# A change to a kernel

A Trainium2 kernel in raw Bass. Each change is traced through the code before it is run; then its result is given, and at the end why.

## The inputs

The reference program's inputs, by name, type and shape:

~~~text
x: float32 [625, 1024]
src: int32 [10625]
dst: int32 [10625]
edge_type_8: int32 [10625]
edge_weight: float32 [10625]
L0_gnn_W: float32 [1024, 1024]
L0_mix_Wq: float32 [1024, 1024]
L0_mix_Wk: float32 [1024, 1024]
L0_mix_Wv: float32 [1024, 1024]
L0_mix_proj: float32 [1024, 256]
L0_ffn_router_w: float32 [1024, 16]
L0_ffn_router_b: float32 [16]
L0_ffn_w_gate: float32 [16, 1024, 1408]
L0_ffn_w_up: float32 [16, 1024, 1408]
L0_ffn_w_down: float32 [16, 1408, 1024]
L0_ffn_sw_gate: float32 [1024, 1408]
L0_ffn_sw_up: float32 [1024, 1408]
L0_ffn_sw_down: float32 [1408, 1024]
L1_gnn_weight: float32 [8, 1024, 1024]
L1_gnn_root: float32 [1024, 1024]
L1_gnn_bias: float32 [1024]
L1_gnn_w_gate: float32 [2048, 1024]
L1_gnn_b_gate: float32 [1024]
L1_mix_Wqkv: float32 [1024, 3072]
L1_mix_bqkv: float32 [3072]
L1_mix_Wout: float32 [1024, 1024]
L1_mix_bout: float32 [1024]
L1_mix_omega: float32 [64, 256]
L1_ffn_w_router: float32 [1024, 8]
L1_ffn_w1: float32 [8, 1024, 64]
L1_ffn_w3: float32 [8, 1024, 64]
L1_ffn_w2: float32 [8, 64, 1024]
L1_ffn_ws1: float32 [1024, 64]
L1_ffn_ws3: float32 [1024, 64]
L1_ffn_ws2: float32 [64, 1024]
~~~

## The kernel

This version passes the check below. Parts that the changes do not touch are left out, as marked.

~~~python
import concourse.bass as bass
from concourse import mybir
ALU = mybir.AluOpType
ACT = mybir.ActivationFunctionType
F32 = mybir.dt.float32
F32R = mybir.dt.float32r
BF16 = mybir.dt.bfloat16
# ... lines 8 to 13 stand in the diff
KD = D // 128
EC = 85
NCH, NBK = 123, 40
NG, GC = 32, 3
NW = NG * GC
E0, C0, F0 = 16, 98, 1408
FB = F0 // 128
NF1 = 5
EPS = 1e-5
SLAB = 212800
UPS = ((0, 512), (512, 1024), (1024, F0))
class Sig:
    def __init__(self, nc, name, step=1):
        self.name, self.sem, self.step, self.n, self.at = name, nc.alloc_semaphore(name), step, 0, {}
    def up(self, *keys):
        self.n += self.step
        for k in keys:
            self.at[k] = self.n
        return self.sem, self.step
class Quiet:
    def matmul(self, *a, **k):
        return self
    transpose = activation = tensor_copy = tensor_tensor = tensor_scalar = scalar_tensor_tensor = matmul
    tensor_tensor_scan = tensor_reduce = reciprocal = memset = bn_stats = bn_aggr = max = max_index = matmul
    dma_start = indirect_dma_start = reg_load = nop = wait_ge = then_inc = matmul
    def snap(self, *a, **k):
# ... lines 40 to 43 left out
    def wait_ge(self, sig, *key):
        v = sig.n if not key else sig.at.get(key[0], 0) if self.counting else sig.at[key[0]]
        if v > self.had.get(sig.name, 0):
            self.e.wait_ge(sig.sem, v)
            self.had[sig.name] = v
class Banks:
# ... lines 50 to 56 left out
    def count(self):
        n = [0] * 8
        for key, got in self.group.items():
            for i, b in enumerate(got):
# ... lines 61 to 64 left out
    def take(self, key, n=1, wide=1):
        got, at = [], self.next
# ... lines 67 to 74 left out
        assert len(got) == n, key
        self.next = at
        self.need[key] = [[self.last[b + j] for j in range(wide) if self.last[b + j]] for b in got]
        for i, b in enumerate(got):
# ... lines 79 to 82 left out
    def before(self, key, i=None):
# ... lines 84 to 91 left out
    def one(self, b, rows=128, a=0, n=512):
        return self.ps[0:rows, b, a:a + n]
    def two(self, b, rows=slice(0, 128)):
        return self.ps[rows, b:b + 2, 0:H]
    def halves(self, b, rows=128):
        return [self.one(b, rows, 0, H), self.one(b + 1, rows, 0, H)]
def shares(k):
    return [(0, 112), (112, TP)] if k == TP else [(0, k)]
# ... lines 100 to 102 left out
class Weights:
# ... lines 104 to 107 left out
        self.all.append(Chunk(key, src, n, region, **how))
    def place(self, raws, rings):
        for r in range(3):
            mine = [c for c in self.all if c.region == r]
            was, held, slot = {}, {}, 0
            for i, c in enumerate(mine):
                c.raw = raws[r][i % len(raws[r])]
                c.raw_over, was[c.raw] = was.get(c.raw), c
                c.at = self.m[c.raw][:, 0:c.n]
                if c.keep:
                    c.hi, c.lo, c.over, c.slot = *c.keep, None, None
                    continue
                c.slot = rings[r][slot % len(rings[r])]
                slot += 1
                c.over, held[c.slot] = held.get(c.slot), c
                c.hi, c.lo = self.m[c.slot + "_h"][:, 0:c.n], self.m[c.slot + "_l"][:, 0:c.n]
        self.rings = rings
    def due(self, key, done):
        i = self.of[key]
        r = self.all[i].region
        end = min(i + len(self.rings[r]), len(self.all))
        while self.all[end - 1].region != r:
            end -= 1
        return self.all[done:end]
class Memory:
    def __init__(self, nc, size):
# ... lines 134 to 140 stand in the diff
def mm3(e, outs, L, Rs, start, stop):
    k = len(outs)
    for part, (l, rp) in enumerate(((L[0], 0), (L[0], 1), (L[1], 0))):
        for i in range(k):
            ins = mm(e, outs[i], l, Rs[i][rp], start and part == 0, stop and part == 2)
    return ins
def tt(e, out, x, y, op):
    return e.tensor_tensor(out, x, y, op)
def ts(e, out, x, s1, s2, op0, op1=None):
    return e.tensor_scalar(out, x, s1, s2, op0) if op1 is None else e.tensor_scalar(out, x, s1, s2, op0, op1)
def stt(e, out, x, s, y, op0, op1):
    return e.scalar_tensor_tensor(out=out, in0=x, scalar=s, in1=y, op0=op0, op1=op1)
def lo_of(e, lo, src, hi):
    return e.tensor_tensor(lo, src, hi.bitcast(F32), ALU.subtract)
def rows(ap, k):
    return ap.rearrange("p (t d) -> p t d", t=k)
def two(ap):
    return ap.rearrange("p (i n) -> p i n", i=2)
def W2(a, lo, hi, half):
    return a[lo * 128:hi * 128, half * 512:(half + 1) * 512].rearrange("(k p) c -> p k c", p=128)
class Program:
    def __init__(self, nc, a, out):
        self.nc, self.a, self.out = nc, a, out
        self.memory(nc)
        m = self.m
# ... lines 166 to 172 stand in the diff
        self.sigs = {}
        self.units = []
        self.width = {f0: 3 if f0 + 3 == FB else 2 for f0 in range(0, FB - 1, 2)}
        for f0, n in self.width.items():
            for f in range(f0, f0 + n):
                self.units += [("gate", f0, f), ("up", f0, f)]
            self.units += [("down", f0, h) for h in range(2)]
        self.x = m["x"][0:TP, :]
        self.ident, self.iota = m["cst"][:, 0:128], m["cst"][:, 128:128 + NT]
        self.weights()
        self.regs = [nc.alloc_register(mybir.EngineType.DVE, f"adj{i}") for i in range(8)]
        self.slots = [nc.alloc_register(mybir.EngineType.SP, f"slot{i}") for i in range(4)]
    def memory(self, nc):
        M = Memory(nc, SLAB)
        o = 0
        self.oR1 = o; o += 2 * 5120 * 4
        self.oR2 = o; o += 2 * 5024 * 4 + 64
        self.oR3 = o; o += 40352
        self.oX = o; o += 5120 * 4
        self.oU = o; o += 5120 * 4
        self.oW = o; o += 2 * 8192 + 3 * 4096
        self.oS = o
        m = self.m = {}
        def at(name, off, n, dt=F32):
            m[name] = M.at(name, off, n, dt)
        def pair(name, off, n):
            at(name + "_h", off, n, F32R)
            at(name + "_l", off + (n * 4 + 31) // 32 * 32, n, F32R)
        R1, R2, R3, U, W = self.oR1, self.oR2, self.oR3, self.oU, self.oW
# ... lines 202 to 213 left out
        for i in range(5):
            at(f"lnx{i}", R3 + 16384 + i * 4096, 1024)
        at("lnt0", R3 + 32160, 1024)
        at("lnt1", R3 + 36256, 1024)
        pair("proj", U, 2048)
        pair("xk", R3, 2048)
        pair("g", R3, 2048)
        pair("gq", U, 2048)
        pair("kv0", R3, 2048)
        pair("kf", R3 + 16384, 1280)
        pair("qf", R3 + 26624, 1256)
        at("hx0", R3 + 36672, 320)
        at("hx1", R3 + 37952, 320)
        at("Aw", R2, T * NT)
        pair("A", R3 + 15168, 3140)
        pair("aw", R2 + 12576, 3140)
        for i in range(5):
            at(f"od{i}", U + i * 2528, NT, F32R)
        for i in range(4):
            for j, n in enumerate(("lc", "lh", "ll")):
                at(f"{n}{i}", U + 12640 + (3 * i + j) * 512, 128, F32R)
        at("wsoh", R2, T * EC, BF16)
        at("wssc", R2 + 864, T * EC, BF16)
        at("wsmk", R2 + 1728, T * EC, BF16)
        at("wst", R2 + 2592, T * EC)
        at("soh", U, NBK * EC, BF16)
# ... lines 240 to 252 stand in the diff
        pair("xe0", R3, KD * C0)
        pair("xe1", R3 + 6272, KD * C0)
        pair("heT", R3 + 12544, FB * C0)
        at("eg", R3 + 21184, F0)
        at("eh", R3 + 26816, F0)
        at("sg", R3 + 32448, NT)
        at("hf", R3 + 34976, NT)
        at("rlt0", R3, NT)
        for i in range(2):
            at(f"eo{i}", U + i * 4096, 1024)
        pair("hid", U + 8192, 2 * NT)
        at("hid2_h", R1 + 37888, NT, F32R)
        at("hid2_l", R3 + 37504, NT, F32R)
        for i in range(7):
            at(f"yg{i}", R3 + i * 4096, 1024)
        for i, n in enumerate(("zk", "zq")):
            pair(n, U + i * 10048, 2 * NT)
        pair("kp0", R3, 1280)
        pair("qp0", R3 + 10240, 1256)
        pair("va", R3 + 20320, 1280)
        pair("kw0", R3 + 30560, 256)
        at("et0", R3 + 32608, 1280)
        at("rt", R3 + 37728, 640)
        at("oT", R1, 8 * NT)
        pair("kp1", R1 + 20096, 1280)
        pair("qp1", R1 + 30336, 1256)
        for k in range(KD):
            o = (U if k < 4 else R3) + (k % 4) * 5056
# ... lines 281 to 288 left out
        pair("TG", R3, 5024)
        pair("gT", R3, NF1 * NT)
        pair("cwT", R3 + 25152, NT)
        at("sel", R3 + 30208, NF1 * 128, F32R)
# ... lines 293 to 315 left out
        at("seb", B, NCH * 4)
        at("bias", B + 1984, NCH)
        at("same", B + 2496, NCH + 1)
        at("brows", B + 3008, NCH, I32)
        at("bslot", B + 3520, NCH)
# ... lines 321 to 324 left out
        at("none", B, NCH * 4)
        at("se", B, NW * 4)
        pair("sw", B + 1984, NW)
        at("off", B + 2752, NG, I32)
        at("n32", B + 2880, NBK, I32)
        at("widx", B + 3040, EC, I32)
        at("dg", B + 3392, NCH + 1, F32R)
        at("idx", B + 4000, EC, I32)
# ... lines 333 to 336 left out
        small("bkr", NCH + 1)
        at("ei", R2 + 27776, 3 * EC, I32)
# ... lines 339 to 343 left out
        assert S1 + 1024 <= o[0]
# ... lines 345 to 359 left out
        small("sgi", T * 2, I32)
        small("sdi", T * 2, I32)
        small("m5", T)
        self.small_end = o[0]
        assert o[0] <= SLAB, o[0]
    def s(self, name):
        if name not in self.sigs:
            self.sigs[name] = Sig(self.nc, name)
        return self.sigs[name]
    def landed(self, name):
        name = "landed_" + name
        if name not in self.sigs:
            self.sigs[name] = Sig(self.nc, name, 16)
        return self.sigs[name]
    def weights(self):
        a, m = self.a, self.m
        W = self.W = Weights(m)
# ... lines 377 to 520 left out
    def sync(self, e):
# ... lines 522 to 524 left out
        for i, n in enumerate(("src", "dst", "edge_type_8")):
# ... lines 526 to 530 left out
        for c in self.W.all:
            if c.key == ("Wk", 3):
                for i, j in shares(TP):
                    e.dma_start(rows(self.x, T)[i:j], a["x"].rearrange("(t p) d -> p t d", p=TP)[i:j]).then_inc(*self.landed("x").up(0))
# ... lines 535 to 549 left out
        for h in range(2):
            q.wait_ge(*self.ps.done(("w2", h), T - 1))
            for i, j in shares(TP):
                c = slice(h * 512, (h + 1) * 512)
                e.dma_start(ov[i:j, :, c], rows(self.x, T)[i:j, :, c]).then_inc(*self.landed(f"out{h}").up(0))
# ... lines 555 to 610 left out
    def t_nat(self, q, name, h, nk, lhs, ready=None, more=(), slot=None):
        group = (name, *more, h)
        if slot:
            was = self.ps.group[(name, *more, 0)]
            self.ps.held, self.ps.next = set(range(8)) - set(was), was[0]
# ... lines 616 to 638 left out
    def v_add_x1(self, q, group, h, t):
# ... lines 640 to 642 left out
        tt(q.e, self.x[:, c], self.ps.one(self.ps.group[group][t], TP), self.x[:, c], ALU.add).then_inc(*self.ps.out(group, t))
# ... lines 644 to 678 left out
    def t_count(self, q, name, nb, scan):
        e, m, ps = q.e, self.m, self.ps
        tot = scan[0:TP, EC - 1:nb * EC:EC]
        b, = ps.take(("counts", name), 1)
        for emptied in ps.before(("counts", name)):
# ... lines 684 to 687 left out
    def t_chunk_ends(self, q):
# ... lines 689 to 694 left out
        mm(e, ps.one(b, 128, 0, NCH + 1), m["ones"][0:NCH, :], m["dg"][0:NCH, :], True, True).then_inc(*self.s("sort_sums").up("chunks"))
# ... lines 696 to 715 left out
    def v_features(self, q):
        e, m, S = q.e, self.m, self.s("sorted")
# ... lines 718 to 748 left out
        off, at = m["off"][0:1, :], m["o2"][0:1, 0:NG]
# ... lines 750 to 754 left out
        ts(e, off, at, float(NT), None, ALU.mult).then_inc(*S.up("off"))
# ... lines 756 to 763 left out
    def v_rank(self, q, name, nb, bucket, soh, ssc, smk):
        e, m, S = q.e, self.m, self.s("sorted")
        q.wait_ge(S)
        tt(e, m[soh][0:TP, :].rearrange("p (b c) -> p b c", b=nb), self.iota[0:TP, 0:nb].unsqueeze(2).to_broadcast([TP, nb, EC]),
# ... lines 768 to 770 left out
    def v_ends(self, q, name, nb, size):
        e, m, ps, S = q.e, self.m, self.ps, self.s("sorted")
        nch, end, base, n32 = m["lg"][0:TP, 0:nb], m["lg"][0:TP, NBK:NBK + nb], m["pr"][0:TP, 0:nb], m["n32"][0:TP, 0:nb]
        one = m["o1"][0:TP, 0:nb]
        group = ("counts", name)
# ... lines 776 to 778 left out
        ts(e, nch, ps.one(b, TP, 64, nb), 1.0, 1.0 / size, ALU.max, ALU.mult).then_inc(*S.up())
        q.wait_ge(S)
        ts(e, n32, nch, 0.5 - 0.5 / size, None, ALU.add).then_inc(*S.up())
# ... lines 782 to 786 left out
        tt(e, nch, end, nch, ALU.subtract).then_inc(*S.up())
        q.wait_ge(S)
        ts(e, nch, nch, float(size), -1.0, ALU.mult, ALU.add).then_inc(*S.up())
        q.wait_ge(S)
        tt(e, base, ps.one(b, TP, 0, nb), nch, ALU.add).then_inc(*ps.out(group))
        q.wait_ge(*ps.done(group))
        return end, base
    def v_positions(self, q, name, a, b, base, pos):
        e, m, S = q.e, self.m, self.s("sorted")
# ... lines 796 to 799 left out
        tt(e, st, of(ssc), base[:, a:b].unsqueeze(2).to_broadcast([TP, b - a, EC]), ALU.add).then_inc(*S.up())
        q.wait_ge(S)
        tt(e, st, st, of(soh), ALU.mult).then_inc(*S.up())
# ... lines 803 to 805 left out
        e, S = q.e, self.s("sorted")
# ... lines 807 to 817 left out
    def v_sort(self, q, step):
        e, m, S = q.e, self.m, self.s("sorted")
        typf, bk, blk = (m[n][0:TP, :] for n in ("typf", "bk", "blk"))
        if step == 0:
# ... lines 822 to 824 left out
            e.memset(m["smk"][0:TP, 0:NBK * EC:EC], 0.0).then_inc(*S.up())
            stt(e, bk, typf, float(T), blk, ALU.mult, ALU.add).then_inc(*S.up())
            self.v_rank(q, "related", NBK, bk, "soh", "ssc", "smk")
        if step == 1:
            self.ends = self.v_ends(q, "related", NBK, 128)
        if step == 2:
            self.v_positions(q, "related", 0, NBK // 2, self.ends[1], bk)
        if step == 3:
            self.v_positions(q, "related", NBK // 2, NBK, self.ends[1], blk)
            q.wait_ge(S)
            tt(e, bk, bk, blk, ALU.add).then_inc(*S.up())
            self.v_index(q, bk, blk, NCH, m["idx"], "idx")
        if step == 4:
            cl = m["o2"][0:NCH, 0:NBK]
            q.wait_ge(self.landed("bcol"), 0)
            ts(e, cl, m["lg"][0:NCH, NBK:2 * NBK], m["bcol"][0:NCH, 33:34], None, ALU.is_le).then_inc(*S.up())
            q.wait_ge(S)
            e.tensor_reduce(m["m5"][0:NCH, 0:1], cl, AX, ALU.add).then_inc(*S.up())
            q.wait_ge(S)
            ts(e, m["dg"][0:NCH, :], self.ident[0:NCH, 0:NCH + 1], m["m5"][0:NCH, 0:1], None, ALU.mult).then_inc(*S.up("chunk ends"))
        if step == 5:
            q.wait_ge(self.s("sort_sums"), "chunks")
            e.tensor_copy(m["bkr"], self.ps.one(self.ps.group["chunks"][0], 128, 0, NCH + 1)).then_inc(*self.ps.out("chunks"))
    def p_sort(self, q):
# ... lines 849 to 861 left out
        for c in range(EC):
            to = bass.IndirectOffsetOnAxis(ap=m["widx"][0:TP, c:c + 1].bitcast(U32), axis=0)
            e.indirect_dma_start(self.d_wedges, to, m["dat"][0:TP, 4 * c:4 * c + 4], None).then_inc(*self.landed("weighted_edges").up(c))
        q.wait_ge(self.landed("weighted_edges"), EC - 1)
        e.dma_start(m["se"], wedges).then_inc(*self.landed("sorted_edges").up(0))
    def p_scatter(self, q, part):
        q.wait_ge(self.s("sorted"), "idx")
        for c in range(part * 10, min(part * 10 + 10, EC)):
            to = bass.IndirectOffsetOnAxis(ap=self.m["idx"][0:TP, c:c + 1].bitcast(U32), axis=0)
            q.e.indirect_dma_start(self.d_edges, to, self.m["dat"][0:TP, 4 * c:4 * c + 4], None).then_inc(*self.landed("edges").up(c))
# ... lines 872 to 896 left out
    def a_norm(self, q, L, t):
        q.wait_ge(self.s("normalized"), (L, t))
        q.e.activation(rows(self.m["nat_h"][0:TP, :], T)[:, t, :], self.layernorm_of(L)[0][t], ACT.Copy).then_inc(*self.s("norm_high").up((L, t)))
# ... lines 900 to 915 left out
    def v_layernorm(self, q, L):
        e, m, ps = q.e, self.m, self.ps
        buf, keep = self.layernorm_of(L)
        S = self.s("deviation")
        x = rows(self.x, T)
# ... lines 921 to 932 left out
        tt(e, r1, r2, r2, ALU.mult).then_inc(*S.up())
        q.wait_ge(S)
        tt(e, r1, r1, r0, ALU.mult).then_inc(*S.up())
# ... lines 936 to 938 left out
        tt(e, rs, r2, r1, ALU.mult).then_inc(*S.up())
        nh, nl = rows(m["nat_h"][0:TP, :], T), rows(m["nat_l"][0:TP, :], T)
# ... lines 941 to 943 left out
        e.memset(Th[:, :, N:NT].bitcast(I32), 0)
        e.memset(Tl[:, :, N:NT].bitcast(I32), 0)
        def norm(t):
# ... lines 947 to 951 left out
            ts(e, buf[t], x[:, t, :], m["mv"][0:TP, 2 * t:2 * t + 1], rs[:, t:t + 1], ALU.subtract, ALU.mult).then_inc(*self.s("normalized").up((L, t)))
        def norm_low(t):
            q.wait_ge(self.s("norm_high"), (L, t))
            lo_of(e, nl[:, t, :], buf[t], nh[:, t, :]).then_inc(*self.s("norm_low").up((L, t)))
# ... lines 956 to 986 left out
    def t_mix0(self, q):
        e, m, ps = q.e, self.m, self.ps
        S = self.s("mix0_sums")
# ... lines 990 to 1005 left out
        for k in range(KD):
# ... lines 1007 to 1009 left out
            for t in range(T):
                c = slice(t * D + k * 128, t * D + (k + 1) * 128)
                R = [(m["kf_h"][0:TP, t * 256:(t + 1) * 256], m["kf_l"][0:TP, t * 256:(t + 1) * 256])]
                ins = mm3(e, [ps.one(b, 128, 0, 256)], (m["nat_h"][0:TP, c], m["nat_l"][0:TP, c]), R, t == 0, t == T - 1)
# ... lines 1014 to 1022 left out
        self.t_count(q, "related", NBK, m["ssc"])
# ... lines 1024 to 1094 left out
    def spread(self, h, t):
        c = slice(t * D + h * 512, t * D + (h + 1) * 512)
        return self.m["nat_h"][0:TP, c], self.m["nat_l"][0:TP, c]
# ... lines 1098 to 1169 left out
    def t_adjacency(self, q):
        e, m, ps = q.e, self.m, self.ps
        for g in range(NG):
            outs = self.t_pair(q, ("weight", g))
            for c in range(g * GC, (g + 1) * GC):
                od = m[f"od{c % 5}"]
                q.wait_ge(self.s("targets"), c)
                for j, n in enumerate(("lh", "ll")):
# ... lines 1178 to 1199 left out
    def v_adjacency(self, q):
        e, m, ps, regs = q.e, self.m, self.ps, self.regs
        for g in range(NG):
            for c in range(g * GC + 5, min(g * GC + 8, NW)):
                self.v_targets(q, c)
            if g % 8 == 0:
                q.wait_ge(self.s("sorted"), "off")
                e.reg_load(regs, m["off"][0:1, g:g + 8])
# ... lines 1208 to 1213 left out
            o = two(m["Aw"][0:TP, bass.ds(v, NT)])
            tt(e, o, ps.two(ps.group["weight", g][0], slice(0, TP)), o, ALU.add).then_inc(*ps.out(("weight", g)))
# ... lines 1216 to 1243 left out
    def v_spread(self, q):
# ... lines 1245 to 1248 left out
        for t in range(T):
            for h in range(2):
# ... lines 1251 to 1253 left out
                tt(e, self.x[:, c], ps.one(ps.group["agg", t][h], TP), self.x[:, c], ALU.add).then_inc(*ps.out(("agg", t), h))
# ... lines 1255 to 1303 left out
    def v_route(self, q, R, step):
        e, m, ps, S = q.e, self.m, self.ps, self.s("routed")
# ... lines 1306 to 1322 left out
        if step == 2:
# ... lines 1324 to 1327 left out
            tt(e, lg, lg, wide(m5), ALU.subtract).then_inc(*S.up((R, "shifted")))
        if step == 3:
# ... lines 1330 to 1334 left out
            tt(e, pr, pr, wide(m5), ALU.mult).then_inc(*S.up())
# ... lines 1336 to 1341 left out
        if step == 4:
# ... lines 1343 to 1346 left out
            for k, n in enumerate(("o1", "o2")):
                o = m[n][0:TP, 0:T * ne].rearrange("p (t e) -> p t e", t=T)
                tt(e, o, iot, i8f[:, :, k:k + 1].to_broadcast([TP, T, ne]), ALU.is_equal).then_inc(*S.up((R, "best")))
# ... lines 1350 to 1357 left out
    def v_chosen(self, q):
        e, m, S = q.e, self.m, self.s("routed")
# ... lines 1360 to 1368 left out
        tt(e, v2, v8[:, :, 0:2], m5.unsqueeze(2).to_broadcast([TP, T, 2]), ALU.mult).then_inc(*S.up())
        tt(e, m["cb"][0:TP, :], m["o1"][0:TP, :], m["o2"][0:TP, :], ALU.add).then_inc(*S.up((0, "chosen")))
    def v_places(self, q, step):
        e, m, ps, S = q.e, self.m, self.ps, self.s("routed")
        pf, wi, sd, sg, sdp = (m[n][0:TP, :] for n in ("pos", "wi", "sd", "sg_", "sdp"))
        r3 = lambda z: z.rearrange("p (t k) -> p t k", t=T)
        if step == 6:
            q1, pos = m["q1"][0:TP, :], r3(pf)
            q.wait_ge(self.s("place_sums"), 0)
            for k, n in enumerate(("o1", "o2")):
                q.wait_ge(S)
                tt(e, q1, ps.one(ps.group["places"][0], TP, 0, 80), m[n][0:TP, :], ALU.mult).then_inc(*ps.out("places", 0, k))
                q.wait_ge(*ps.done("places", 0, k))
                e.tensor_reduce(pos[:, :, k], q1.rearrange("p (t e) -> p t e", t=T), AX, ALU.add).then_inc(*S.up())
        if step == 7:
# ... lines 1384 to 1391 left out
            tt(e, sd, sg, sdp, ALU.subtract).then_inc(*S.up())
            q.wait_ge(S)
            tt(e, sd, sd, wi, ALU.mult).then_inc(*S.up())
            q.wait_ge(S)
            tt(e, sd, sd, sdp, ALU.add).then_inc(*S.up())
            q.wait_ge(S)
            e.tensor_copy(m["sdi"][0:TP, :], sd).then_inc(*S.up("to"))
# ... lines 1399 to 1403 left out
            tt(e, m["vs"][0:TP, :], m["vs"][0:TP, :], wi, ALU.mult).then_inc(*S.up("share"))
        if step > 7:
# ... lines 1406 to 1409 left out
            tt(e, self.x[:, c], self.x[:, c], m["xn"][0:TP, c], ALU.add).then_inc(*self.s("x_plus_xn").up(t))
# ... lines 1411 to 1441 left out
    def v_unit(self, q, i):
# ... lines 1443 to 1446 left out
        elif kind == "up":
# ... lines 1448 to 1453 left out
            tt(e, two(m["hf"]), ps.two(ps.group["swu", z][0]), two(m["sg"]), ALU.mult).then_inc(*ps.out(("swu", z)))
# ... lines 1455 to 1504 left out
    def t_up(self, q, n, x):
# ... lines 1506 to 1511 left out
        for k in range(KD):
            hi, lo = self.t_chunk(q, (n, x, k))
            L = tuple(self.m[f"xe{x % 2}_{j}"][:, k * C0:(k + 1) * C0] for j in "hl")
            ins = mm3(q.e, [ps.one(bs[i], C0, 0, b - a) for i, (a, b) in enumerate(UPS)], L, [(hi[:, a:b], lo[:, a:b]) for a, b in UPS],
# ... lines 1516 to 1540 left out
    def a_experts(self, q):
# ... lines 1542 to 1554 left out
        for x in range(E0 + 1):
            if x < E0:
                for k in range(KD):
                    self.a_high(q, ("wg", x, k))
                for i, (a, b) in enumerate(UPS):
# ... lines 1560 to 1672 left out
    def v_product(self, q, x, i):
# ... lines 1674 to 1679 left out
        tt(q.e, m["eh"][0:C0, a:b], ps.one(ps.group["wu", x][i], C0, 0, b - a), m["eg"][0:C0, a:b], ALU.mult).then_inc(*ps.out(("wu", x), i))
# ... lines 1681 to 1690 left out
    def p_experts(self, q):
        e, m = q.e, self.m
        q.wait_ge(self.s("routed"), "to")
        q.wait_ge(self.landed("no_tokens"), 0)
        for i in range(2 * T):
            q.wait_ge(self.s("normalized"), (1, i // 2))
            to = bass.IndirectOffsetOnAxis(ap=m["sdi"][0:TP, i:i + 1].bitcast(U32), axis=0)
            e.indirect_dma_start(self.ei[:, :], to, m["xn"][0:TP, (i // 2) * D:(i // 2 + 1) * D], None).then_inc(*self.landed("placed").up(i))
# ... lines 1699 to 1711 left out
        for i in range(2 * T):
            if i > 6:
                q.wait_ge(self.s("combined"), i - 7)
            of = bass.IndirectOffsetOnAxis(ap=m["sgi"][0:TP, i:i + 1].bitcast(U32), axis=0)
            e.indirect_dma_start(m[f"yg{i % 7}"][0:TP, :], None, self.eo[:, :], of).then_inc(*self.landed(f"gathered{i % 7}").up(i))
    def p_keep(self, q):
        e, m, ps = q.e, self.m, self.ps
        for i, (n, b) in enumerate((("nh", "nat_h"), ("nl", "nat_l"), ("th", "T_h"), ("tl", "T_l"))):
# ... lines 1720 to 1726 left out
            for f, g in shares(k):
                e.dma_start(self.d[n][f:g, 0:r], m[b][f:g, 0:r].bitcast(F32)).then_inc(*self.landed("kept_norm").up(i))
    def om(self, s, a, b):
        return tuple(self.m["om_" + j][:, s * 256 + a:s * 256 + b] for j in "hl")
    def blocks(self):
        keys = [("Wout", h, i) for h in range(2) for i in range(4)] + [("root", o) for o in range(KD)]
        n = 0
        for b, key in enumerate(keys):
            size = 10 if b < 8 else 8
            yield b, key, [c for c in range(n - 8, n + size - 8) if 0 <= c < NCH]
            n += size
    def tally_halves(self, c):
        ps = self.ps
        if c + 8 < 80:
            return [(i, slice(i * H, (i + 1) * H), ps.one(ps.group["tally", c][i], 128, 0, H)) for i in range(2)]
        return [(0, slice(0, NT), ps.two(ps.group["tally", c][0]))]
    def t_tally(self, q, slot):
        m, ps = self.m, self.ps
        c = slot - 8
        if not 0 <= c < NCH:
            return
        if slot < 80:
            bs = ps.take(("tally", c), 2)
        else:
            b, = ps.take(("tally", c), 1, 2)
            bs = [b, b + 1]
        for emptied in ps.before(("tally", c)):
            q.wait_ge(*emptied)
        q.wait_ge(self.s("chunk_sources"), c)
        q.wait_ge(self.s("chunk_signs"), c)
        for h in range(2):
            ins = mm(q.e, ps.one(bs[h], 128, 0, H), m[f"blc{c % 5}"], m[f"bod{c % 8}"][:, h * H:(h + 1) * H], True, True)
        ins.then_inc(*self.s("tallied").up(c))
    def a_signs(self, q, chunks):
        m = self.m
        for c in chunks:
            q.wait_ge(self.s("chunk_bias"), 0)
            if c > 7:
                q.wait_ge(self.s("tallied"), c - 8)
# ... lines 1766 to 1775 stand in the diff
                for j, _, _ in self.tally_halves(c - 1):
                    q.wait_ge(*ps.done(("tally", c - 1), j))
                ins = stt(q.e, shape(acc[:, cut]), shape(was[:, cut]), m["same"][:, c:c + 1], src, ALU.mult, ALU.add)
            else:
                q.wait_ge(self.s("attended"), 7)
                ins = q.e.tensor_copy(acc[:, cut], src)
            ins.then_inc(*ps.out(("tally", c), i))
    def v_slots(self, q):
        e, m, S = q.e, self.m, self.s("slots")
        bkr, nxt = m["bkr"][:, 0:NCH], m["bkr"][:, 1:NCH + 1]
        same, slot = m["same"], m["bslot"]
        q.wait_ge(self.s("feature_low"), ("q", 7, 1))
        e.memset(same[:, 0:1], 0.0).then_inc(*S.up())
        tt(e, same[:, 1:NCH + 1], bkr, nxt, ALU.is_equal).then_inc(*S.up())
        stt(e, slot, self.iota[:, 0:NCH], float(NBK + 1), bkr, ALU.add, ALU.subtract).then_inc(*S.up())
        q.wait_ge(S)
        tt(e, slot, slot, same[:, 1:NCH + 1], ALU.mult).then_inc(*S.up())
        q.wait_ge(S)
        tt(e, slot, slot, bkr, ALU.add).then_inc(*S.up())
        q.wait_ge(S)
        ts(e, m["brows"], slot, 128.0, None, ALU.mult).then_inc(*S.up("rows"))
        q.wait_ge(self.landed("chunks_again"), 0)
        ts(e, m["bias"], m["seb"].rearrange("p (c f) -> p c f", f=4)[:, :, 1], -1.0, -0.5, ALU.mult, ALU.add).then_inc(*self.s("chunk_bias").up(0))
    def p_tallies(self, q):
        e, m = q.e, self.m
        seb = m["seb"].rearrange("p (c f) -> p c f", f=4)
        q.wait_ge(self.s("feature_low"), ("q", 7, 1))
        q.wait_ge(self.landed("edges"), EC - 1)
        e.dma_start(m["seb"], self.d_edges.rearrange("(p c) f -> p (c f)", p=128)).then_inc(*self.landed("chunks_again").up(0))
        q.wait_ge(self.landed("chunks_again"), 0)
        for c in range(NCH):
            if c > 4:
                q.wait_ge(self.s("tallied"), c - 5)
# ... lines 1809 to 1815 stand in the diff
            q.wait_ge(self.s("high"), c.key)
            lo_of(q.e, c.lo, c.at, c.hi).then_inc(*self.s("low_by_gpsimd").up(c.key))
    def s_store_tallies(self, q, chunks):
        e, m = q.e, self.m
        for c in chunks:
            q.wait_ge(self.s("slots"), "rows")
            e.reg_load(self.slots[c % 4], m["brows"][0:1, c:c + 1])
# ... lines 1823 to 1829 stand in the diff
        q.wait_ge(*self.T_ready(2))
        self.t_trn(q, ("qkv", 8))
        self.t_trn(q, ("qkv", 0))
        for p in range(8):
            self.t_keys(q, p, 0)
            self.t_queries(q, p, 0)
            if p:
                self.t_attend(q, p - 1, 1)
            self.t_trn(q, ("qkv", 16 + p))
            self.t_keys(q, p, 1)
            bs = ps.take(("v", p), 2)
            for emptied in ps.before(("v", p)):
                q.wait_ge(*emptied)
            q.wait_ge(*ps.done(("qkv", 16 + p)))
            vf = m["oT"][:, 7 * NT:8 * NT]
            for t in range(T):
                ins = e.transpose(ps.one(bs[t // 4], TP, (t % 4) * 128, 128), vf[:, t * TP:(t + 1) * TP], self.ident)
            ins.then_inc(*self.s("turned_values").up(p))
            if p < 7:
                self.t_trn(q, ("qkv", 9 + p))
            self.t_queries(q, p, 1)
            self.t_values(q, p, 0)
            if p < 7:
                self.t_trn(q, ("qkv", 1 + p))
            self.t_turn_values(q, p, 0)
            self.t_values(q, p, 1)
# ... lines 1856 to 1859 left out
        self.t_nat(q, "Wout", 0, KD, oh, lambda k: (self.s("out_low"), k), slot=0)
        self.t_nat(q, "Wout", 1, KD, oh, slot=40)
    def t_keys(self, q, p, s):
# ... lines 1863 to 1871 left out
        ins.then_inc(*self.s("attention_sums").up(key))
    def t_queries(self, q, p, s):
# ... lines 1874 to 1882 left out
        ins.then_inc(*self.s("attention_sums").up(key))
    def t_values(self, q, p, s):
# ... lines 1885 to 1896 left out
        ins.then_inc(*self.s("attention_sums").up(key))
    def t_turn_values(self, q, p, s):
# ... lines 1899 to 1906 left out
        ins.then_inc(*self.s("attention_sums").up(key))
    def t_attend(self, q, p, s):
# ... lines 1909 to 1917 left out
        ins.then_inc(*self.s("attention_sums").up(key))
# ... lines 1919 to 1928 left out
    def a_feature(self, q, kind, p, s):
        e, m, ps = q.e, self.m, self.ps
        dst, cut, et = self.feature_of(kind, p, s)
        q.wait_ge(self.s("attention_sums"), (kind, p, s))
        q.wait_ge(self.s("z_low") if s == 0 else self.s("feature_low"), ("z" + kind, p) if s == 0 else (kind, p, 0))
        if p:
            q.wait_ge(self.s("attention_sums"), ("kv" if kind == "k" else "out", p - 1, s))
        elif s:
            q.wait_ge(self.landed("kept_norm"), 3)
        for i, (c, src) in enumerate(self.pieces(kind, p, s)):
# ... lines 1939 to 1943 left out
        dst, cut, et = self.feature_of(kind, p, s)
# ... lines 1945 to 1966 left out
    def v_z(self, q, nm, p):
# ... lines 1968 to 1971 left out
        if p:
            q.wait_ge(self.s("attention_sums"), (nm[1], p - 1, 1))
# ... lines 1974 to 1977 left out
    def a_attention(self, q):
# ... lines 1979 to 1985 left out
        for p in range(8):
# ... lines 1987 to 1995 left out
            else:
                q.wait_ge(self.landed("kept_norm"), 3)
            e.activation(two(vf), ps.two(ps.group["qkv", 16 + p][0]), ACT.Identity, bias=m["bcol"][:, 40 + p:41 + p]).then_inc(*ps.out(("qkv", 16 + p)))
            self.a_feature(q, "k", p, 1)
            for i in range(2):
                hi, _, src = self.va(p, i)
                q.wait_ge(self.s("turned_values"), p)
                if p:
                    q.wait_ge(self.s("attention_sums"), ("kv", p - 1, 1))
# ... lines 2005 to 2030 left out
    def a_part(self, q, k):
        q.wait_ge(self.s("attended"), 6 if k < 4 else 7)
        q.wait_ge(self.s("attention_sums"), ("q", 7, 1) if k < 4 else ("out", 7, 1))
        q.e.activation(self.m[f"oh{k}"], self.m["oT"][:, k * NT:(k + 1) * NT], ACT.Copy).then_inc(*self.s("out_high").up(k))
    def v_part(self, q, k):
        q.wait_ge(self.s("out_high"), k)
        lo_of(q.e, self.m[f"ol{k}"], self.m["oT"][:, k * NT:(k + 1) * NT], self.m[f"oh{k}"]).then_inc(*self.s("out_low").up(k))
    def a_kvf(self, q, p, s):
        q.wait_ge(self.s("attention_sums"), ("kv", p, s))
        if p:
            q.wait_ge(self.s("attention_sums"), ("kw", p - 1, s))
        q.e.activation(self.m[f"kvf{s}"], self.ps.one(self.ps.group["kv", p, s][0], 128, 0, 256), ACT.Copy).then_inc(*self.ps.out(("kv", p, s)))
    def a_kw(self, q, p, s):
        q.wait_ge(self.s("attention_sums"), ("kw", p, s))
        if p:
            q.wait_ge(self.s("attention_sums"), ("out", p - 1, s))
# ... lines 2047 to 2050 left out
    def a_out(self, q, p, s):
        num = (slice(0, 64), slice(64, 128))[s]
        q.wait_ge(self.s("attention_sums"), ("out", p, s))
        q.wait_ge(self.landed("kept_norm"), 3)
        q.e.activation(two(self.m["oT"][num, p * NT:(p + 1) * NT]), self.ps.two(self.ps.group["out", p, s][0], num), ACT.Copy).then_inc(*self.ps.out(("out", p, s), 0, "num"))
    def v_out(self, q, p, s):
        num, den = ((slice(0, 64), slice(64, 128)), (slice(64, 128), slice(0, 64)))[s]
        rt = two(self.m["rt"][:, 0:NT])
        q.wait_ge(self.s("attention_sums"), ("out", p, s))
# ... lines 2060 to 2062 left out
    def v_tail(self, q, p):
# ... lines 2064 to 2071 left out
        tt(q.e, o, o, rt, ALU.mult).then_inc(*self.s("attended").up(p))
    def v_attention(self, q):
# ... lines 2074 to 2076 left out
        for i, (j, v) in enumerate((("h", 1.0), ("l", 0.0))):
# ... lines 2078 to 2130 left out
            ins = mm3(q.e, outs, (hi[:, c], lo[:, c]), self.Tk(k), k == 0, k == KD - 1)
        ins.then_inc(*self.s("product").up(key))
    def counts(self, r):
        return self.m["A_" + "hl"[r % 2]]
    def t_count_in(self, q, r):
        m = self.m
        outs = self.t_pair(q, ("in", r))
        q.wait_ge(self.s("ones_again"), 0)
        for s in range(T):
            q.wait_ge(self.s("counts"), r if r else (0, s))
            for i in range(2):
                ins = mm(q.e, outs[i], m["ones"][0:TP, :], self.counts(r)[0:TP, s * NT + i * H:s * NT + (i + 1) * H], s == 0, s == T - 1)
        ins.then_inc(*self.s("counted_in").up(r))
    def t_sums(self, q, r):
        e, m = q.e, self.m
        q.wait_ge(self.landed("norm_by_nodes"), 1)
        for k in range(KD):
            outs = self.t_pair(q, (("agg", r), k))
            for s in range(T):
                q.wait_ge(self.s("counts"), r)
                c = slice(s * D + k * 128, s * D + (k + 1) * 128)
                for j in "hl":
                    for i in range(2):
                        ins = mm(e, outs[i], m["nat_" + j][0:TP, c], self.counts(r)[0:TP, s * NT + i * H:s * NT + (i + 1) * H],
                                 s == 0 and j == "h", s == T - 1 and j == "l")
            ins.then_inc(*self.s("aggregated").up((("agg", r), k)))
# ... lines 2157 to 2168 stand in the diff
            if not b:
                self.a_signs(q, blocks[0][2])
            ahead = blocks[b + 1][2] if b < 15 else []
            self.a_signs(q, ahead[:8])
            if b > 7:
                self.a_root(q, b - 8)
            self.a_signs(q, ahead[8:])
        for r in range(8):
            for k in range(KD):
                q.wait_ge(*ps.done((("agg", r), k)))
                q.wait_ge(self.s("aggregated"), (("agg", r), k))
                e.activation(m["T_h"][:, k * NT:(k + 1) * NT], m[f"ta{k % 2}"], ACT.Copy).then_inc(*self.s("mean_high").up((r, k)))
            if r == 7:
                for i, (n, b) in enumerate((("th", "TG_h"), ("tl", "TG_l"))):
                    q.wait_ge(self.s("mean_high"), (7, KD - 1))
                    q.wait_ge(self.s("mean_low"), (7, KD - 1))
                    e.dma_start(m[b].bitcast(F32), self.d[n][:, 0:5024]).then_inc(*self.landed("norm_turned").up(i))
            for o in range(KD):
                self.a_high(q, ("rel", r, o))
                if r == 7:
                    q.wait_ge(*ps.done(("rel", 7, o)))
                    e.activation(m["uT_h"][:, o * NT:(o + 1) * NT], ua[:, o * NT:(o + 1) * NT], ACT.Copy).then_inc(*self.s("u_high").up(o))
    def a_root(self, q, o):
        m, ps = self.m, self.ps
        q.wait_ge(self.s("product"), ("root", o))
        q.wait_ge(self.s("product"), ("Wout", 1, 3))
        q.e.activation(two(m["ua"][:, o * NT:(o + 1) * NT]), ps.two(ps.group["root", o][0]), ACT.Identity, bias=m["bcol"][:, 16 + o:17 + o]).then_inc(*ps.out(("root", o)))
    def v_over(self, q, r):
        m, ps = self.m, self.ps
        q.wait_ge(self.s("counted_in"), r)
        if r:
            q.wait_ge(*ps.done((("agg", r - 1), KD - 1)))
        else:
            q.wait_ge(self.s("product"), ("Wout", 1, 3))
        ts(q.e, two(m["icnt"]), ps.two(ps.group["in", r][0]), 2.0, None, ALU.max).then_inc(*ps.out(("in", r)))
        q.wait_ge(*ps.done(("in", r)))
        q.e.reciprocal(m["icnt"], m["icnt"]).then_inc(*self.s("over_count").up(r))
    def v_mean(self, q, r, k):
        m, ps = self.m, self.ps
        q.wait_ge(self.s("aggregated"), (("agg", r), k))
        q.wait_ge(self.s("over_count"), r)
        if r or k > 1:
            was = (r, k - 2) if k > 1 else (r - 1, KD - 2 + k)
# ... lines 2212 to 2219 stand in the diff
        c = slice(k * NT, (k + 1) * NT)
        q.wait_ge(self.s("mean_high"), (r, k))
        lo_of(q.e, m["T_l"][:, c], m[f"ta{k % 2}"], m["T_h"][:, c]).then_inc(*self.s("mean_low").up((r, k)))
    def v_relations(self, q):
        e, m, ps = q.e, self.m, self.ps
        ua = m["ua"]
        for b, key, chunks in self.blocks():
            if b == 9:
                q.wait_ge(self.s("attention_sums"), ("out", 7, 1))
                e.memset(m["ones"].bitcast(F32), 1.0).then_inc(*self.s("ones_again").up(0))
            if b == 8:
                for t in range(T):
                    self.v_add_x1(q, ("Wout", 1), 1, t)
            for i in range(max(len(chunks), 5)):
                if b == 4 and i < T:
                    self.v_add_x1(q, ("Wout", 0), 0, i)
                if i < len(chunks):
                    self.v_tally(q, chunks[i])
                if i == 4:
# ... lines 2239 to 2244 stand in the diff
                    self.v_mean(q, r, k)
                if k:
                    self.v_mean_low(q, r, k - 1)
            for o in range(KD):
                key = ("rel", r, o)
                self.v_low(q, key)
                uo = two(ua[:, o * NT:(o + 1) * NT])
                q.wait_ge(self.s("product"), key)
                q.wait_ge(*ps.done(("rel", r - 1, o) if r else ("root", o)))
                tt(e, uo, ps.two(ps.group[key][0]), uo, ALU.add).then_inc(*ps.out(key))
                if r == 7:
# ... lines 2256 to 2281 stand in the diff
            outs = self.t_pair(q, ("z", o))
            for part, nm in enumerate(("uT", "TG")):
                key = ("zgate", o, part)
                hi, lo = self.t_chunk(q, key)
                if part:
                    q.wait_ge(self.landed("norm_turned"), 1)
                for k in range(KD):
                    if not part:
                        q.wait_ge(self.s("u_low"), k)
                    c = slice(k * 128, (k + 1) * 128)
                    ins = mm3(e, outs, (hi[:, c], lo[:, c]), self.Tk(k, nm), part == 0 and k == 0, part == 1 and k == KD - 1)
                ins.then_inc(*self.s("product").up(key))
            if o:
                self.t_back(q, o - 1)
        self.t_back(q, KD - 1)
    def t_back(self, q, o):
        ps = self.ps
        bs = ps.take(("back", o), 2)
        for emptied in ps.before(("back", o)):
            q.wait_ge(*emptied)
        q.wait_ge(self.s("gated"), o)
        for t in range(T):
            ins = q.e.transpose(ps.one(bs[t // 4], TP, (t % 4) * 128, 128), self.m[f"t3{o % 2}"][:, t * TP:(t + 1) * TP], self.ident)
        ins.then_inc(*self.s("back").up(o))
    def a_gate(self, q):
        e, m, ps = q.e, self.m, self.ps
# ... lines 2308 to 2319 left out
    def v_gate(self, q):
# ... lines 2321 to 2323 left out
        for o in range(KD):
# ... lines 2325 to 2332 left out
            tt(e, t2, m["TG_h"][:, c].bitcast(F32), m["TG_l"][:, c].bitcast(F32), ALU.add).then_inc(*G.up())
            q.wait_ge(G)
            q.wait_ge(self.s("tanh"), o)
            tt(e, t1, t1, t2, ALU.subtract).then_inc(*G.up())
            q.wait_ge(G)
            q.wait_ge(*ps.done(("z", o)))
            tt(e, t1, t1, t0, ALU.mult).then_inc(*G.up())
# ... lines 2340 to 2346 left out
    def v_back(self, q, o):
        ps = self.ps
        bs = ps.group["back", o]
        xv = rows(self.x, T)[:, :, o * 128:(o + 1) * 128]
        q.wait_ge(self.s("back"), o)
        q.wait_ge(*self.xd)
        tt(q.e, xv[:, 0:4, :], ps.one(bs[0], TP).rearrange("p (t c) -> p t c", t=4), xv[:, 0:4, :], ALU.add).then_inc(*ps.out(("back", o), 0))
        tt(q.e, xv[:, 4, :], ps.one(bs[1], TP, 0, 128), xv[:, 4, :], ALU.add).then_inc(*ps.out(("back", o), 1))
# ... lines 2355 to 2376 left out
    def t_weigh(self, q, j):
# ... lines 2378 to 2382 left out
        for i in range(2):
            for jj, n in enumerate(("cwT_h", "cwT_l")):
# ... lines 2385 to 2411 left out
    def v_ffn(self, q):
        e, m, ps = q.e, self.m, self.ps
        q.wait_ge(self.s("back"), KD - 1)
        e.memset(m["cwT_h"][:, N:NT].bitcast(I32), 0)
        e.memset(m["cwT_l"][:, N:NT].bitcast(I32), 0)
# ... lines 2417 to 2419 left out
        for j in range(NF1):
# ... lines 2421 to 2432 left out
            tt(e, g, ps.two(ps.group["w3", j][0]), two(m["sa"]), ALU.mult).then_inc(*ps.out(("w3", j)))
            for i in self.weighed(j):
# ... lines 2435 to 2437 left out
                tt(e, two(g), ps.two(ps.group["cwj", i][0]), two(g), ALU.mult).then_inc(*ps.out(("cwj", i)))
# ... lines 2439 to 2444 left out
    def v_weighted(self, q):
        e, m, S = q.e, self.m, self.s("routed")
# ... lines 2447 to 2453 left out
        tt(e, o1, o1, o2, ALU.add).then_inc(*S.up())
# ... lines 2455 to 2500 left out
def kernel(**inputs):
# ... lines 2502 to 2507 left out
    for name, v in _arrays(inputs).items():
        arrays[f"in_{name}"] = v
        args[name] = nc.dram_tensor(f"in_{name}", v.shape, _mybir.dt.from_np(v.dtype), kind="ExternalInput").ap()
    out = nc.dram_tensor("out_0", (N, D), F32, kind="ExternalOutput").ap()
# ... lines 2512 to 2514 left out
~~~

## The check

Each version is built for the chip and then run in the instruction-level simulator with its race detector on. The run must end, and the outputs must be finite and agree with the reference within bounds. A version can fail by a data race, a semaphore race, a deadlock, NaN or inf, wrong values, a read of memory that it has not written, or a refusal by the build. The simulator fills memory that was never written with NaN and refuses most reads of bytes that still belong to an earlier tile. The race detector takes semaphore waits and drains, with what follows from them, as order. Queue order serves between TensorE's matmuls and transposes, except in the row-tile case below; on another engine it does not order a compute instruction's write after an earlier compute instruction's read, whatever the distance. It also counts as data races, when nothing orders them, two engines on one PSUM bank and 32-partition quadrant, reads included; two matmuls from different row tiles of one tiling mode into one bank and quadrant; and two Pool instructions in which different Q7 cores both read or both write the same 16 partitions, the cores being counted from each operand's start partition. A wait on an engine's compute instruction covers its earlier compute instructions. Most reads of SBUF or PSUM bytes last written under another tensor's name are refused, padding included.

## Change 1, to the kernel above

~~~diff
--- before.py
+++ after.py
@@ -8,6 +8,7 @@
 I32 = mybir.dt.int32
 U32 = mybir.dt.uint32
 U16 = mybir.dt.uint16
+I16 = mybir.dt.int16
 AX = mybir.AxisListType.X
 N, D, T, TP = 625, 1024, 5, 125
 NT, H = 628, 314
@@ -134,7 +135,7 @@
         self.nc, self.base, self.size = nc, (nc.sbuf_base + 31) // 32 * 32, size
         nc.alloc_sbuf_tensor("slab", [128, size // 4], F32)
     def at(self, name, off, n, dt=F32):
-        assert off % 32 == 0 and off + n * (2 if dt in (BF16, U16) else 4) <= self.size, (name, off, n)
+        assert off % 32 == 0 and off + n * (2 if dt in (BF16, U16, I16) else 4) <= self.size, (name, off, n)
         return self.nc.alloc_sbuf_tensor_at(name, [128, n], dt, offset=self.base + off)[:, :]
 def mm(e, out, l, r, start, stop):
     return e.matmul(out, l, r, start=start, stop=stop, skip_group_check=True)
@@ -166,7 +167,7 @@
         self.d = {n: nc.dram_tensor("scr_" + n, (128, 5120), F32).ap() for n in ("nh", "nl", "th", "tl")}
         self.d_wedges = nc.dram_tensor("scr_wedges", (128 * NW, 4), F32).ap()
         self.d_edges = nc.dram_tensor("scr_edges", (128 * NCH, 4), F32).ap()
-        self.d_adj = nc.dram_tensor("scr_adj", ((NBK + 1 + NCH) * 128, NT), F32).ap()
+        self.d_adj = nc.dram_tensor("scr_adj", ((NBK + 1 + NCH) * 128, NT), I16).ap()
         self.ei = nc.dram_tensor("scr_ei", (E0 * C0 + 2 * N, D), F32).ap()
         self.eo = nc.dram_tensor("scr_eo", (E0 * C0, D), F32).ap()
         self.ps = Banks(nc)
@@ -240,13 +241,14 @@
         at("ssc", U + 6816, NBK * EC, BF16)
         at("smk", U + 13632, NBK * EC, BF16)
         at("st1", U + 13632, NBK // 2 * EC)
-        for i in range(4):
-            at(f"acc{i}", R3 + 20224 + i * 2528, NT)
+        for i in range(7):
+            at(f"acc{i}", R3 + 20224 + i * 1280, NT, I16)
         for i in range(7):
             at(f"bod{i}", R3 + 30336 + i * 1280, NT, BF16)
         for i in range(4):
             at(f"blc{i}", R3 + 39296 + i * 256, 128, BF16)
-        at("steps", R3, T * NT)
+        for i in range(2):
+            at(f"steps{i}", R3 + i * 6288 // 32 * 32, T * NT, I16)
         at("icnt", R3 + 12576, NT)
         at("xn", R1, 5120)
         at("xin", R1, 1024)
@@ -1766,10 +1768,10 @@
             q.e.activation(m[f"bod{c % 8}"], self.iota, ACT.Sign, bias=m["bias"][:, c:c + 1]).then_inc(*self.s("chunk_signs").up(c))
     def v_tally(self, q, c):
         m, ps = self.m, self.ps
-        acc, was = m[f"acc{c % 4}"], m[f"acc{(c - 1) % 4}"]
+        acc, was = m[f"acc{c % 7}"], m[f"acc{(c - 1) % 7}"]
         q.wait_ge(self.s("tallied"), c)
-        if c > 3:
-            q.wait_ge(self.landed(f"tally{c % 4}"), c - 4)
+        if c > 6:
+            q.wait_ge(self.landed(f"tally{c % 7}"), c - 7)
         for i, cut, src in self.tally_halves(c):
             shape = two if len(src.shape) == 3 else (lambda z: z)
             if c:
@@ -1809,7 +1811,16 @@
             else:
                 q.wait_ge(self.s("attended"), 7)
                 q.wait_ge(self.s("chunk_bias"), 0)
+            if c in (64, 72):
+                self.p_back(q, c == 72)
             e.tensor_scalar(m[f"blc{c % 5}"], self.iota[:, 0:128], seb[:, c, 0:1], None, ALU.is_equal).then_inc(*self.s("chunk_sources").up(c))
+    def p_back(self, q, i):
+        n, b = (("nh", "nat_h"), ("nl", "nat_l"))[i]
+        q.wait_ge(self.s("attention_sums"), ("out", 7, 1))
+        q.wait_ge(self.s("out_low"), 7)
+        q.wait_ge(self.landed("kept_norm"), 3)
+        for f, g in shares(TP):
+            q.e.dma_start(self.m[b][f:g, :].bitcast(F32), self.d[n][f:g, :]).then_inc(*self.landed("norm_by_nodes").up(i))
     def p_low(self, q, key):
         c = self.W.all[self.W.of[key]]
         if c.pool:
@@ -1823,7 +1834,7 @@
             v = e.snap(self.slots[c % 4], min_val=0, max_val=(NBK + NCH) * 128)
             for i, _, _ in self.tally_halves(c):
                 q.wait_ge(*self.ps.done(("tally", c), i))
-            e.dma_start(self.d_adj[bass.ds(v, 128), :], m[f"acc{c % 4}"]).then_inc(*self.landed(f"tally{c % 4}").up(c))
+            e.dma_start(self.d_adj[bass.ds(v, 128), :], m[f"acc{c % 7}"]).then_inc(*self.landed(f"tally{c % 7}").up(c))
     def t_attention(self, q):
         e, m, ps = q.e, self.m, self.ps
         q.wait_ge(*self.low(("om", 0)))
@@ -2157,12 +2168,7 @@
     def a_relations(self, q):
         e, m, ps = q.e, self.m, self.ps
         ua = m["ua"]
-        for i, (n, b) in enumerate((("nh", "nat_h"), ("nl", "nat_l"))):
-            q.wait_ge(self.s("attention_sums"), ("out", 7, 1))
-            q.wait_ge(self.s("out_low"), 7)
-            q.wait_ge(self.landed("kept_norm"), 3)
-            for f, g in shares(TP):
-                e.dma_start(m[b][f:g, :].bitcast(F32), self.d[n][f:g, :]).then_inc(*self.landed("norm_by_nodes").up(i))
+        q.wait_ge(self.landed("kept_norm"), 3)
         blocks = list(self.blocks())
         for b, key, _ in blocks:
             self.a_high(q, key)
@@ -2212,8 +2218,7 @@
             q.wait_ge(self.s("mean_high"), was)
             q.wait_ge(self.s("mean_low"), was)
         else:
-            for i in range(4):
-                q.wait_ge(self.landed(f"tally{i}"), NCH - 1 - (NCH - 1 - i) % 4)
+            self.all_stored(q)
         tt(q.e, two(m[f"ta{k % 2}"]), ps.two(ps.group[("agg", r), k][0]), two(m["icnt"]), ALU.mult).then_inc(*ps.out((("agg", r), k)))
     def v_mean_low(self, q, r, k):
         m = self.m
@@ -2239,6 +2244,8 @@
                     self.v_low(q, key)
         self.xd = ps.done(("Wout", 1), T - 1)
         for r in range(8):
+            if r == 0:
+                self.v_counts(q, 0)
             self.v_over(q, r)
             for k in range(KD + 1):
                 if k < KD:
@@ -2256,26 +2263,38 @@
                     c = slice(o * NT, (o + 1) * NT)
                     q.wait_ge(self.s("u_high"), o)
                     lo_of(e, m["uT_l"][:, c], ua[:, c], m["uT_h"][:, c]).then_inc(*self.s("u_low").up(o))
+                if o == 2 and r < 7:
+                    self.v_counts(q, r + 1)
     def p_relations(self, q):
         e, m = q.e, self.m
         q.wait_ge(self.s("product"), ("Wout", 1, 3))
-        for i in range(4):
-            q.wait_ge(self.landed(f"tally{i}"), NCH - 1 - (NCH - 1 - i) % 4)
-        for r in range(2):
-            e.memset(self.counts(r)[0:TP, NT - 1:T * NT:NT].bitcast(I32), 0).then_inc(*self.s("counts").up())
-        steps = rows(m["steps"], T)
+        self.all_stored(q)
         for t in range(T):
-            e.dma_start(steps[:, t, :], self.d_adj[t * 128:(t + 1) * 128, :]).then_inc(*self.landed(f"steps{t}").up(0))
-        for t in range(T):
-            q.wait_ge(self.landed(f"steps{t}"), 0)
-            e.tensor_tensor(rows(self.counts(0), T)[:, t, 0:NT - 1], steps[:, t, 1:NT], steps[:, t, 0:NT - 1], ALU.subtract).then_inc(*self.s("counts").up((0, t), 0))
+            e.dma_start(rows(m["steps0"], T)[:, t, :], self.d_adj[t * 128:(t + 1) * 128, :]).then_inc(*self.landed(f"steps_of_block{t}").up(0))
         for r in range(1, 8):
-            q.wait_ge(self.s("counts"), r - 1)
-            e.dma_start(steps, self.d_adj[r * T * 128:(r + 1) * T * 128, :].rearrange("(s p) n -> p s n", p=128)).then_inc(*self.landed("steps").up(r))
-            q.wait_ge(self.landed("steps"), r)
+            if r > 1:
+                q.wait_ge(self.s("counts"), r - 2)
+            self.p_steps(q, r)
+    def v_counts(self, q, r):
+        m = self.m
+        steps, to = rows(m[f"steps{r % 2}"], T), rows(self.counts(r), T)
+        if r == 0:
+            self.all_stored(q)
+            for i in range(2):
+                q.e.memset(self.counts(i)[0:TP, NT - 1:T * NT:NT].bitcast(I32), 0)
+            for t in range(T):
+                q.wait_ge(self.landed(f"steps_of_block{t}"), 0)
+                tt(q.e, to[:, t, 0:NT - 1], steps[:, t, 1:NT], steps[:, t, 0:NT - 1], ALU.subtract).then_inc(*self.s("counts").up((0, t), 0))
+        else:
+            q.wait_ge(self.landed(f"steps{r % 2}"), r)
             if r > 1:
                 q.wait_ge(self.s("aggregated"), (("agg", r - 2), KD - 1))
-            e.tensor_tensor(rows(self.counts(r), T)[:, :, 0:NT - 1], steps[:, :, 1:NT], steps[:, :, 0:NT - 1], ALU.subtract).then_inc(*self.s("counts").up(r))
+            tt(q.e, to[:, :, 0:NT - 1], steps[:, :, 1:NT], steps[:, :, 0:NT - 1], ALU.subtract).then_inc(*self.s("counts").up(r))
+    def p_steps(self, q, r):
+        q.e.dma_start(rows(self.m[f"steps{r % 2}"], T), self.d_adj[r * T * 128:(r + 1) * T * 128, :].rearrange("(s p) n -> p s n", p=128)).then_inc(*self.landed(f"steps{r % 2}").up(r))
+    def all_stored(self, q):
+        for i in range(7):
+            q.wait_ge(self.landed(f"tally{i}"), NCH - 1 - (NCH - 1 - i) % 7)
     def t_gate(self, q):
         e, m, ps = q.e, self.m, self.ps
         for o in range(KD):
~~~

### Trace

1. Hunks in order.
- `I16` is defined. `Memory.at` counts 2 bytes for it. `d_adj` becomes int16.
- `acc0..6` are int16 at R3+20224, pitch 1280, and `steps0/1` are int16 at `R3 + i * 6288 // 32 * 32`.
- `v_tally` cycles 7 buffers and semaphores `tally{c % 7}`.
- `p_tallies` calls `p_back` at c = 64 and 72, so the `nat_h`/`nat_l` reloads move from the ACT queue to Pool.
- `s_store_tallies` stores from 7 buffers.
- `a_relations` loses the reloads and two of its waits.
- `v_mean` calls `all_stored`.
- `v_relations` calls `v_counts`, so the subtractions move from Pool to VectorE.
- `p_relations` only loads steps. `v_counts`, `p_steps` and `all_stored` are new.

2. `acc`: 628 × 2 = 1256 bytes in a pitch of 1280. acc6 ends at 20224 + 6·1280 + 1256 = 29160, below `bod0` at 30336. All lie in the range the four old buffers held (up to 30336). Buffers are disjoint and 32-aligned.

3. `v_tally` by hand. At c = 0, acc0 is written after `attended` 7. At c = 6, acc6 is written with acc5 as `was`, with no store wait needed. At c = 7, acc0 is reused and `q.wait_ge(self.landed(f"tally{c % 7}"), c - 7)` waits for store 0. At c = 122, 122 % 7 = 3 and the wait is for store 115. Reading `was` is covered by `ps.done(("tally", c - 1), j)`. The operands are int16 SBUF, an fp32 scalar and one PSUM input; that is one PSUM operand, and the output is in SBUF, so the 4-byte PSUM write rule does not apply. The values are sums of ±1, integers that int16 holds for edge counts of this size. It closes.

4. `all_stored`: `NCH - 1 - (NCH - 1 - i) % 7` gives for i = 0: 122 − 3 = 119 = 7·17; i = 3: 122; i = 6: 122 − 4 = 118, with 118 % 7 = 6. Each is the last store on its semaphore, so the waits name existing keys.

5. `p_back` at c = 64. Does Pool hang? It waits for `("out", 7, 1)`, `out_low` 7 and `kept_norm` 3. Chunk 64 belongs to slot 72, in the eighth Wout block, and Wout itself consumes `out_low`; none of these waits needs chunk 64. The DMA is fp32 to fp32 after the bitcast, so no cast. Two shares each raise 16 twice, so key 1 is 64, the sum of all four; `t_sums` waits for that. No early pass.

6. ACT lost `("out", 7, 1)` and `out_low` 7. Can `a_signs` write `bod` over live attention data? bod0 at 30336..31592 overlies `va` and `kw0`. ACT has met `("out", 7, 1)` in `a_out` and in `a_part` for k ≥ 4, and `attended` 7 there too, which covers `rt` under bod5 and bod6. The place of `bod7` is among the left-out lines, so nothing is claimed for it.

7. `v_counts(0)`: the memsets touch A_h (R3+15168..27728) and A_l (27744..40304), over acc, bod, blc and oh7/ol7. VectorE waits `all_stored`, so acc is read out. It met `tallied` 122 in its last `v_tally`, and a wait on a TensorE instruction covers the earlier ones, the Wout matmuls in slots 0 to 79 included. The memsets have no increment, but the first `counts` increment on VectorE comes after them and covers them. Columns 627 (memset) and 0..626 (subtraction) are disjoint. The int16 inputs subtract in fp32 into `A_*`.

8. Buffer reuse of A: `v_counts(r)` for r > 1 waits `("agg", r - 2), KD - 1`. It is called at o == 2 of round r − 1, where TensorE is already past that round. No cycle of waits. Keys of `landed("steps0")` are 2, 4, 6 and of `steps1` 1, 3, 5, 7, each waited in turn.

9. Addresses of `steps`. Precedence is left to right: `i * 6288 // 32 * 32`. For i = 0: 0. For i = 1: 6288 // 32 = 196, times 32 = 6272. One buffer is T·NT = 5 · 628 = 3140 elements, or 6280 bytes. So `steps0` spans R3+0..6280 and `steps1` spans R3+6272..12552. Do they overlap? 6280 > 6272: 8 bytes are shared. They are elements 3136..3139 of `steps0`, block t = 4 (starting at 2512), columns 624..627; in `steps1` they are block 0, columns 0..3. The upper end 12552 is below `icnt` at 12576, so only the middle clashes. The alignment assert passes and `at` makes no test of overlap, as aliases are used throughout.

10. Are accesses to the 8 bytes ordered? Pool issues five loads `e.dma_start(rows(m["steps0"], T)[:, t, :], ...)`, then at r = 1 calls `self.p_steps(q, r)`. The guard `if r > 1:` skips the only wait, so the steps1 load is issued straight behind the block 4 load. Both write R3+6272..6280 on all 128 partitions. The Trainium skill's DMA page says two DMAs through the same engine or queue are not ordered and that only the completion semaphore orders them. Nothing waits on `steps_of_block4` between them. That is a write against a write with no order, on every schedule.

11. The read side. `v_counts(0)` at t = 4 waits `steps_of_block4` and reads `steps[:, 4, 1:628]` and `[:, 4, 0:627]`, which include the shared columns. The steps1 load is not ordered with that read either: the wait on `landed("steps1")` comes only in `v_counts(1)`. If steps1 has landed already, the read also meets bytes last written under another name; in either order the write and the read race.

12. Later rounds repeat it. `p_steps(2)` waits only for `counts` 0, then writes the tail of steps0 over columns 0..3 of steps1's block 0. `v_counts(1)` may be reading them; `counts` 1 is not waited until r = 3.

13. Weighing: the overlap is certain from the arithmetic. The first conflict is the unordered pair of Pool-issued loads, before any VectorE read of block 4 matters. The unordered read of block 4 clashes too, but the racing writes precede it. The other hunks close on their printed lines. Forecast: a data race on the 8 bytes shared by `steps0` and `steps1`.

Verdict before the run: it fails with a data race (chance of passing: 4 in 100).

### Result

The version failed with a data race.

~~~text
RaceCondition: Single-core race (core 0)
WRITE(steps1_146) without proper synchronization with prior op WRITE(steps0_145) that updates landed_steps_of_block4 to 16, but this WRITE only waited on landed_steps_of_block4 >= 0. Both are SDMA packets (numbered per (queue, engine) ring, over the whole run, in the order their producers registered them): prior is packets on SWDGE queue 0 (qPoolDynamic) engines 0,1,2,3,4,5,6,7,8,9,10,11,12,13,14,15 (#224 on engine 0); current is packets on SWDGE queue 0 (qPoolDynamic) engines 0,1,2,3,4,5,6,7,8,9,10,11,12,13,14,15 (#225 on engine 0): same ring (engine 0), but no packet from #224 up to (not inc [cut]
Prior Instruction I-28083 :  PL DMACopy out=[dt.int16@steps0_145_set+2512:[[3140, 128], [1, 628]]] in=[dt.int16@scr_adj_set+321536:[[628, 128], [1, 628]]] queue=qPoolDynamic mode=Copy oob_is_err=True cce_op=AluOpType.bypass single_packet=False ant_dge_precooked=False  update:S[landed_steps_of_block4]+=16
Current Instruction I-28084 :  PL DMACopy out=[dt.int16@steps1_146_set:[[3140, 128], [628, 5], [1, 628]]] in=[dt.int16@scr_adj_set+401920:[[628, 128], [80384, 5], [1, 628]]] queue=qPoolDynamic mode=Copy oob_is_err=True cce_op=AluOpType.bypass single_packet=False ant_dge_precooked=False  update:S[landed_steps1]+=16
~~~

## Trying a fix

Steps 9 and 10 already found this fault. The prior write `steps0_145`, elements 2512 to 3139, and the current write `steps1_146` (I-28084) meet on 8 bytes, with `landed_steps_of_block4` waited only to 0. The repair needs an aligned pitch of 6304, and `icnt` beyond byte 12584.

~~~diff
--- before.py
+++ after.py
@@ -249,6 +249,6 @@
             at(f"blc{i}", R3 + 39296 + i * 256, 128, BF16)
         for i in range(2):
-            at(f"steps{i}", R3 + i * 6288 // 32 * 32, T * NT, I16)
-        at("icnt", R3 + 12576, NT)
+            at(f"steps{i}", R3 + i * 6304, T * NT, I16)
+        at("icnt", R3 + 12608, NT)
         at("xn", R1, 5120)
         at("xin", R1, 1024)
~~~

`steps0` ends at R3+6280, `steps1` spans 6304 to 12584, and `icnt` spans 12608 to 15120, below `A_h` at 15168. The first loads are then disjoint, and later ones wait for the counts that last read their own buffer. The moved `icnt` still overlies only `oh6` and `ol6` among the attention parts, which end at 15152. The risk left is an alias in left-out lines, or a second fault in the new VectorE counts that the race hid. Chance of passing: 85 in 100.

The patched version passed the check.

The run confirms that the check passes once `steps0`, `steps1` and `icnt` share no byte; the patched version was not run on a chip. It cures the fault, adds no wait and gives up only a few bytes of padding. The forecast's "only `oh6` and `ol6`" is false: `qp0_h`, R3+10240 to 15264, also lies under `icnt`. The end at 15152 that the forecast gives for `oh6` and `ol6` rests on left-out lines.

## Why change 1 failed

The deciding rule, in the message and on the Trainium skill's DMA page, is that sharing a ring or queue does not order two DMAs' writes; the completion semaphore does.

Before the change there was one `steps` buffer, and `q.wait_ge(self.s("counts"), r - 1)` stood ahead of every whole-buffer load, the one for r = 1 included.

A chip could be harmed too: either load may land last, so columns 0 to 3 of block 0 in `steps1` or columns 624 to 627 of block 4 in `steps0` can hold the other's data, and the counts go wrong (not run).

The trace in hindsight. The forecast of the trace was right. Steps 9 and 10 decided it and hold. The result settles which conflict is met first, as step 13 ranked it, ahead of the read clash of step 11 and the repeat of step 12; those two were not run. The patched version has neither, since the buffers no longer share bytes. Step 6 left `bod7` open because its lines are left out. The passing run raised no race there in the simulator.

To carry over. When one buffer is split into two at computed offsets, evaluate the offset expression in Python's order and compare each end in bytes with the next start. If they overlap, check whether a completion wait separates the DMA loads, since the queue does not.
